# A change to a kernel

A Trainium2 kernel in raw Bass. Each change is traced through the code before it is run; then its result is given, and at the end why.

## The kernel

This version passes the check below.

~~~python
import concourse.bass as bass
from concourse import mybir
from contextlib import ExitStack
def adaln_rnn_moe_kernel(nc, x, cond, wx, wh, b, norm_scale, wg, bg, w1, b1, w2, b2, out):
    F32 = mybir.dt.float32
    F32R = mybir.dt.float32r
    U32 = mybir.dt.uint32
    ALU = mybir.AluOpType
    ACT = mybir.ActivationFunctionType
    AX = mybir.AxisListType
    N, T, D = x.shape
    E, H, I2 = w1.shape
    P = 128
    W = 512
    K = 4
    LIMIT, EPS = 7.0, 1e-05
    TL = P // N
    NT = N * T // P
    NG = 4
    EG = E // NG
    NP = E // 2
    HI, LO, HI2 = 0, 32, 64
    CHUNKS = [2, 2, 4]
    NC = len(CHUNKS)
    TILE0 = [sum(CHUNKS[:c]) for c in range(NC + 1)]
    EXPERTS = [W // (n * P) for n in CHUNKS]
    UNIT0 = [sum(E // r for r in EXPERTS[:c]) for c in range(NC + 1)]
    NU = UNIT0[NC]
    WARM, WARM_START, WARM_STEP = 512, 9, 2
    LAG = 3
    SUM_DEPTH = 5
    GROUP0 = list(range(CHUNKS[0])) + list(range(CHUNKS[0], NT + 1, 2))
    NQ = NT // 2
    PW = 2 * P
    STEP_SLOTS = 2
    W1_AT = 2
    HEAD = TL * CHUNKS[0]
    STATS = [None] + [(TL * 2 * (q + 1) - 1 - HEAD) // STEP_SLOTS + 1 for q in range(1, NQ)]
    RSTD, ROUTE, GATES, GATES_T = [[None] + [v + k for v in STATS[1:]] for k in (1, 2, 3, 4)]
    ROWS_OUT = [UNIT0[c + 1] + LAG + 2 for c in range(NC - 1)] + [None]
    ctx = ExitStack()
    with ctx:
        def sb(name, shape, dt=F32):
            return ctx.enter_context(nc.sbuf_tensor(name, shape, dt))
        def pb(name):
            return ctx.enter_context(nc.psum_tensor(name, [P, W], F32))
        def sem(name):
            return ctx.enter_context(nc.semaphore(name))
        rows = sb("rows", [N + 2, D])
        wx_sb = sb("wx_sb", [D, H])
        wh_sb = sb("wh_sb", [H, H])
        x_sb = sb("x_sb", [N, T, D])
        b1_sb = sb("b1_sb", [E, I2])
        wg_sb = sb("wg_sb", [H, E])
        bg_sb = sb("bg_sb", [P, E])
        b2_sb = sb("b2_sb", [HI2 + E, H])
        w1_sb = sb("w1_sb", [H, E, I2])
        w2_sb = sb("w2_sb", [P, E, H])
        warm = sb("warm", [P, WARM], mybir.dt.bfloat16)
        ident = sb("ident", [P, P])
        zeros = sb("zeros", [P, P])
        ones = sb("ones", [P, 1])
        neg_half = sb("neg_half", [P, 1])
        euler = sb("euler", [P, 2, K - 1])
        limit_col = sb("limit_col", [P, 1])
        iota_e = sb("iota_e", [P, E])
        pair_id = sb("pair_id", [P, E])
        select = sb("select", [P, E, P], F32R)
        wg_scaled = sb("wg_scaled", [H, E])
        b_col = sb("b_col", [P, 2])
        lim_b1a = sb("lim_b1a", [P, E])
        one_b1b = sb("one_b1b", [P, E])
        b2_hi = sb("b2_hi", [HI2 + E, H], F32R)
        b2_rows = sb("b2_rows", [P, H], F32R)
        w1_hi = sb("w1_hi", [H, E, 2, P], F32R)
        w1_lo = sb("w1_lo", [H, E, 2, P], F32R)
        w2_hi = sb("w2_hi", [P, E, H], F32R)
        w2_lo = sb("w2_lo", [P, E, H], F32R)
        xT = sb("xT", [D, NT * P])
        hT = sb("hT", [H, (T + 1) * N])
        xh = sb("xh", [H, NT * P])
        sq = sb("sq", [H, NT * P])
        xn = sb("xn", [H, NT * P])
        xn_hi = sb("xn_hi", [H, NT * P], F32R)
        xn_lo = sb("xn_lo", [H, NT * P], F32R)
        meansq = sb("meansq", [P, NT])
        rstd = sb("rstd", [P, NT])
        raw = sb("raw", [P, NT, E])
        logits = sb("logits", [P, NT, E])
        top = sb("top", [P, NT, 8])
        top_i = sb("top_i", [P, NT, 8], U32)
        top_f = sb("top_f", [P, NT, K])
        diff = sb("diff", [P, NT, K])
        expo = sb("expo", [P, NT, K])
        den = sb("den", [P, NT])
        inv = sb("inv", [P, NT])
        gate_k = sb("gate_k", [P, NT, K])
        hot = sb("hot", [P, NT, E, K])
        gate_sum = sb("gate_sum", [P, NT, E])
        gates = sb("gates", [P, NT, E])
        gate_parts = sb("gate_parts", [P, NT, P], F32R)
        gT = sb("gT", [P, NT * P], F32R)
        relu_a = sb("relu_a", [P, 2, W])
        swish = sb("swish", [P, 3, W])
        lin = sb("lin", [P, 2, W])
        act = sb("act", [P, 2, W])
        actg = sb("actg", [P, 3, W])
        act_hi = sb("act_hi", [P, SUM_DEPTH, W], F32R)
        act_lo = sb("act_lo", [P, SUM_DEPTH, W], F32R)
        yT = sb("yT", [P, NT * P])
        y_sb = sb("y_sb", [P, NT, D])
        psA = [pb("psA0"), pb("psA1")]
        psB = [pb("psB0"), pb("psB1")]
        psG, psY, psR, psM = pb("psG"), pb("psY"), pb("psR"), pb("psM")
        rows_loaded = sem("rows_loaded")
        x0_loaded = sem("x0_loaded")
        x_loaded = sem("x_loaded")
        wx_loaded = sem("wx_loaded")
        wh_loaded = sem("wh_loaded")
        b1_loaded = sem("b1_loaded")
        wg_loaded = sem("wg_loaded")
        bg_loaded = sem("bg_loaded")
        b2_loaded = sem("b2_loaded")
        w1_loaded = [sem(f"w1_loaded{g}") for g in range(NG)]
        w2_loaded = [sem(f"w2_loaded{g}") for g in range(NG)]
        warm_ready = sem("warm_ready")
        ident_ready = sem("ident_ready")
        consts_ready = sem("consts_ready")
        x_t = sem("x_t")
        xT_ready = sem("xT_ready")
        wg_ready = sem("wg_ready")
        b2_rows_ready = sem("b2_rows_ready")
        select_ready = sem("select_ready")
        w1_ready = sem("w1_ready")
        w1_hi_ready = sem("w1_hi_ready")
        w2_ready = sem("w2_ready")
        m_mm = sem("m_mm")
        m_read = sem("m_read")
        step_mm = sem("step_mm")
        step_done = sem("step_done")
        sq_ready = sem("sq_ready")
        xh_ready = sem("xh_ready")
        rstd_ready = sem("rstd_ready")
        xn_ready = sem("xn_ready")
        top_ready = sem("top_ready")
        index_ready = sem("index_ready")
        hot_ready = sem("hot_ready")
        parts_ready = sem("parts_ready")
        gT_ready = sem("gT_ready")
        a_mm = sem("a_mm")
        b_mm = sem("b_mm")
        g_mm = sem("g_mm")
        y_mm = sem("y_mm")
        relu_done = sem("relu_done")
        swish_done = sem("swish_done")
        lin_done = sem("lin_done")
        act_done = sem("act_done")
        actg_done = sem("actg_done")
        hi_done = sem("hi_done")
        lo_done = sem("lo_done")
        last_lo_done = sem("last_lo_done")
        yT_ready = sem("yT_ready")
        stored = sem("stored")
        dve_chain = sem("dve_chain")
        pool_chain = sem("pool_chain")
        block = ctx.enter_context(nc.Block())
        out_v = out.rearrange("n (j s) d -> s n j d", s=TL)
        w1_v = w1.rearrange("e h i -> h e i")
        w2_v = w2.rearrange("e i h -> i e h")
        def cols(c):
            return slice(TILE0[c] * P, TILE0[c + 1] * P)
        def hcols(c):
            return slice(N + TILE0[c] * P, N + TILE0[c + 1] * P)
        def tiles(c):
            return slice(TILE0[c], TILE0[c + 1])
        def group_tiles(g):
            return range(GROUP0[g], GROUP0[g + 1])
        def group_cols(g, at=0):
            return slice(at + GROUP0[g] * P, at + GROUP0[g + 1] * P)
        def last_group(c):
            return GROUP0.index(TILE0[c + 1]) - 1
        def pair_tiles(q):
            return range(2 * q, 2 * q + 2)
        def pair_group(q):
            return GROUP0.index(2 * q + 2) - 1
        def first_pair(c):
            return TILE0[c] // 2
        def unit(u):
            c = max(k for k in range(NC) if UNIT0[k] <= u)
            return c, (u - UNIT0[c]) * EXPERTS[c], EXPERTS[c]
        def part(c, k):
            return slice(k * CHUNKS[c] * P, (k + 1) * CHUNKS[c] * P)
        def width(u):
            c, e0, r = unit(u)
            return r * CHUNKS[c] * P
        def steps_at(u, slot):
            t = HEAD + STEP_SLOTS * u + slot
            return [t] if slot < STEP_SLOTS and t < T else []
        def step_psum(t):
            return psR[:, (t % TL) * N:(t % TL + 1) * N]
        def at(table, v):
            return [k for k, w in enumerate(table) if w is not None and w == v]
        def psM_turn(what):
            order = ["rows", "b1"] + [(k, g) for g in range(last_group(0) + 1) for k in ("stats", "rstd")]
            order.append(("gates", 0))
            later = []
            for q in range(1, NQ):
                g = pair_group(q)
                later += [(STATS[q], 1, ("stats", g)), (RSTD[q], 2, ("rstd", g)), (GATES_T[q], 3, ("gates", q))]
            later += [(ROWS_OUT[c], 4, ("out", c)) for c in range(NC - 1)]
            order += [k[2] for k in sorted(later, key=lambda k: k[:2])] + [("out", NC - 1)]
            return order.index(what) + 1
        @block.sync
        def _(sp):
            sp.dma_start(rows[0:N, :], cond).then_inc(rows_loaded, 16)
            sp.dma_start(x_sb[:, 0:TL, :], x[:, 0:TL, :]).then_inc(x0_loaded, 16)
            sp.dma_start(rows[N:N + 1, :], b.rearrange("(a n) -> a n", a=1)).then_inc(rows_loaded, 16)
            sp.dma_start(rows[N + 1:N + 2, :], norm_scale.rearrange("(a n) -> a n", a=1)).then_inc(rows_loaded, 16)
            sp.dma_start(x_sb[:, TL:T, :], x[:, TL:T, :]).then_inc(x_loaded, 16)
            sp.dma_start(wg_sb[:, :], wg).then_inc(wg_loaded, 16)
            for g in range(NG):
                ge = slice(g * EG, (g + 1) * EG)
                sp.dma_start(w1_sb[:, ge, :], w1_v[:, ge, :]).then_inc(w1_loaded[g], 16)
                if g == 0:
                    sp.dma_start(b1_sb[:, :], b1).then_inc(b1_loaded, 16)
                if g == 1:
                    sp.dma_start(bg_sb[:, :], bg.partition_broadcast(P)).then_inc(bg_loaded, 16)
                sp.dma_start(w2_sb[:, ge, :], w2_v[:, ge, :]).then_inc(w2_loaded[g], 16)
            for r in (HI, LO, HI2):
                sp.dma_start(b2_sb[r:r + E, :], b2).then_inc(b2_loaded, 16)
            for c in range(NC):
                sp.wait_ge(m_read, psM_turn(("out", c)))
                for s in range(TL):
                    sp.dma_start(out_v[s][:, tiles(c), :], y_sb[s * N:(s + 1) * N, tiles(c), :]).then_inc(stored, 16)
            sp.wait_ge(stored, 16 * TL * NC)
        @block.gpsimd
        def _(pool):
            chain = [0]
            def link(ins):
                chain[0] += 1
                ins.then_inc(pool_chain, 1)
                pool.wait_ge(pool_chain, chain[0])
            pool.dma_start(wx_sb[:, :], wx).then_inc(wx_loaded, 16)
            pool.dma_start(wh_sb[:, :], wh).then_inc(wh_loaded, 16)
            link(nc.gpsimd.memset(zeros[:, :], 0.0))
            nc.gpsimd.affine_select(out=ident[:, :], in_=zeros[:, :], compare_op=ALU.not_equal, fill=1.0, base=0,
                                    pattern=[[-1, P]], channel_multiplier=1).then_inc(ident_ready, 1)
            nc.gpsimd.memset(ones[:, :], 1.0)
            nc.gpsimd.memset(neg_half[:, :], -0.5)
            nc.gpsimd.memset(euler[:, :, :], 2.718281828459045)
            nc.gpsimd.memset(limit_col[:, :], LIMIT)
            nc.gpsimd.memset(expo[:, :, 0:1], 1.0)
            nc.gpsimd.iota(iota_e[:, :], pattern=[[1, E]], base=0, channel_multiplier=0,
                           allow_small_or_imprecise_dtypes=True)
            nc.gpsimd.memset(gate_parts[:, :, :].bitcast(F32), 0.0).then_inc(consts_ready, 1)
            pool.wait_ge(consts_ready, 1)
            def square(g):
                pool.wait_ge(step_done, TL * GROUP0[g + 1])
                h = hT[:, group_cols(g, N)]
                nc.gpsimd.tensor_tensor(sq[:, group_cols(g)], h, h, ALU.mult).then_inc(sq_ready, 1)
            def power_rstd(g):
                ts = group_tiles(g)
                pool.wait_ge(m_read, psM_turn(("stats", g)))
                nc.gpsimd.tensor_tensor(rstd[:, ts.start:ts.stop], meansq[:, ts.start:ts.stop],
                                        neg_half[:, :].to_broadcast([P, len(ts)]), ALU.pow).then_inc(rstd_ready, 1)
            def one_hot(q):
                ts = pair_tiles(q)
                tq = slice(ts.start, ts.stop)
                pool.wait_ge(top_ready, q + 1)
                link(nc.gpsimd.tensor_tensor(expo[:, tq, 1:K], euler[:, :, :], diff[:, tq, 1:K], ALU.pow))
                pool.wait_ge(index_ready, q + 1)
                for j in ts:
                    last = nc.gpsimd.tensor_tensor(hot[:, j, :, :], hot[:, j, :, :],
                                                   expo[:, j:j + 1, :].to_broadcast([P, E, K]), ALU.mult)
                last.then_inc(hot_ready, 1)
            def split_w2(p):
                pe_ = slice(2 * p, 2 * p + 2)
                pool.wait_ge(w2_loaded[2 * p // EG], 16)
                link(nc.gpsimd.tensor_copy(w2_hi[:, pe_, :], w2_sb[:, pe_, :]))
                nc.gpsimd.tensor_tensor(w2_lo[:, pe_, :], w2_sb[:, pe_, :], w2_hi[:, pe_, :].bitcast(F32),
                                        ALU.subtract).then_inc(w2_ready, 1)
            def add_residuals(q):
                qc = slice(q * PW, (q + 1) * PW)
                pool.wait_ge(step_done, 2 * TL * (q + 1))
                pool.wait_ge(xT_ready, 3)
                nc.gpsimd.tensor_tensor(xh[:, qc], xT[:, qc], hT[:, N + q * PW:N + (q + 1) * PW],
                                        ALU.add).then_inc(xh_ready, 1)
            split_w2(0)
            power_rstd(0)
            split_w2(1)
            power_rstd(1)
            split_w2(2)
            one_hot(0)
            for v in range(NU + 1):
                if 1 <= v <= NU - 1:
                    u = v - 1
                    pool.wait_ge(hi_done, u + 1)
                    if u >= SUM_DEPTH:
                        pool.wait_ge(y_mm, u - SUM_DEPTH + 1)
                    w = width(u)
                    nc.gpsimd.tensor_tensor(act_lo[:, u % SUM_DEPTH, 0:w], actg[:, u % 3, 0:w],
                                            act_hi[:, u % SUM_DEPTH, 0:w].bitcast(F32),
                                            ALU.subtract).then_inc(lo_done, 1)
                if v + 3 < NP:
                    split_w2(v + 3)
                for q in at(STATS, v + 1):
                    square(pair_group(q))
                for q in at(STATS, v):
                    power_rstd(pair_group(q))
                for q in at(ROUTE, v):
                    one_hot(q)
                for q in at(RSTD, v):
                    if q == 1:
                        add_residuals(0)
                    add_residuals(q)
        @block.scalar
        def _(acte):
            acte.wait_ge(ident_ready, 1)
            nc.scalar.activation(act[:, 0, 0:1], zeros[:, 0:1], ACT.Gelu_apprx_sigmoid)
            def tanh(t):
                acte.wait_ge(step_mm, t + 1)
                nc.scalar.activation(hT[:, (t + 1) * N:(t + 2) * N], step_psum(t), ACT.Tanh,
                                     bias=b_col[:, 0:1]).then_inc(step_done, 1)
            def w1_high(k):
                p, a = k // 2, k % 2
                pe_ = slice(2 * p, 2 * p + 2)
                acte.wait_ge(w1_loaded[2 * p // EG], 16)
                nc.scalar.activation(w1_hi[:, pe_, a, :], w1_sb[:, pe_, a::2], ACT.Copy).then_inc(w1_hi_ready, 1)
            def act_high(u):
                acte.wait_ge(actg_done, u + 1)
                if u >= SUM_DEPTH:
                    acte.wait_ge(y_mm, u - SUM_DEPTH + 1)
                w = width(u)
                nc.scalar.activation(act_hi[:, u % SUM_DEPTH, 0:w], actg[:, u % 3, 0:w], ACT.Copy).then_inc(hi_done, 1)
            acte.wait_ge(m_read, psM_turn("rows"))
            for t in range(HEAD):
                tanh(t)
                if W1_AT <= t:
                    w1_high(t - W1_AT)
            acte.wait_ge(consts_ready, 1)
            for k in range(HEAD - W1_AT, 2 * NP):
                w1_high(k)
            for u in range(NU):
                c, e0, r = unit(u)
                if u == 0:
                    acte.wait_ge(m_read, psM_turn("b1"))
                acte.wait_ge(a_mm, u + 1)
                if u >= 2:
                    acte.wait_ge(swish_done, u - 1)
                for k in range(r):
                    o = part(c, k)
                    last = nc.scalar.activation(relu_a[:, u % 2, o], psA[u % 2][:, o], ACT.Relu, scale=-1.0,
                                                bias=lim_b1a[:, e0 + k:e0 + k + 1])
                last.then_inc(relu_done, 1)
                for t in steps_at(u, 0):
                    tanh(t)
                acte.wait_ge(relu_done, u + 1)
                if u >= 3:
                    acte.wait_ge(act_done, u - 2)
                w = width(u)
                nc.scalar.activation(swish[:, u % 3, 0:w], relu_a[:, u % 2, 0:w], ACT.Gelu_apprx_sigmoid, scale=-1.0,
                                     bias=limit_col[:, :]).then_inc(swish_done, 1)
                for t in steps_at(u, 1):
                    tanh(t)
                if u >= 1:
                    act_high(u - 1)
                for t in steps_at(u, 2):
                    tanh(t)
            act_high(NU - 1)
        @block.vector
        def _(dve):
            chain = [0]
            def link(ins):
                chain[0] += 1
                ins.then_inc(dve_chain, 1)
                dve.wait_ge(dve_chain, chain[0])
            def square(g):
                dve.wait_ge(step_done, TL * GROUP0[g + 1])
                h = hT[:, group_cols(g, N)]
                nc.vector.tensor_tensor(sq[:, group_cols(g)], h, h, ALU.mult).then_inc(sq_ready, 1)
            def stats(g):
                ts = group_tiles(g)
                n = len(ts)
                dve.wait_ge(m_mm, psM_turn(("stats", g)))
                nc.vector.tensor_copy(raw[:, ts.start:ts.stop, :],
                                      psM[:, 16:16 + n * E].rearrange("p (j e) -> p j e", e=E))
                nc.vector.tensor_scalar(meansq[:, ts.start:ts.stop], psM[:, 0:n], 1.0 / H, EPS, ALU.mult,
                                        ALU.add).then_inc(m_read, 1)
            def normalise(g):
                m = psM_turn(("rstd", g))
                dve.wait_ge(m_mm, m)
                nc.vector.scalar_tensor_tensor(xn[:, group_cols(g)], hT[:, group_cols(g, N)], b_col[:, 1:2],
                                               psM[:, 0:len(group_tiles(g)) * P], ALU.mult, ALU.mult).then_inc(m_read, 1)
                dve.wait_ge(m_read, m)
                link(nc.vector.tensor_copy(xn_hi[:, group_cols(g)], xn[:, group_cols(g)]))
                nc.vector.tensor_tensor(xn_lo[:, group_cols(g)], xn[:, group_cols(g)],
                                        xn_hi[:, group_cols(g)].bitcast(F32), ALU.subtract).then_inc(xn_ready, 1)
            def route(q):
                ts = pair_tiles(q)
                tq = slice(ts.start, ts.stop)
                dve.wait_ge(rstd_ready, pair_group(q) + 1)
                for j in ts:
                    last = nc.vector.scalar_tensor_tensor(logits[:, j, :], raw[:, j, :], rstd[:, j:j + 1], bg_sb[:, :],
                                                          ALU.mult, ALU.add)
                link(last)
                for j in ts:
                    last = nc.vector.max(top[:, j, :], logits[:, j, :])
                link(last)
                nc.vector.tensor_tensor(diff[:, tq, :], top[:, tq, 0:K], top[:, tq, 0:1].to_broadcast([P, 2, K]),
                                        ALU.subtract).then_inc(top_ready, 1)
                for j in ts:
                    last = nc.vector.max_index(top_i[:, j, :], top[:, j, :], logits[:, j, :])
                link(last)
                link(nc.vector.tensor_copy(top_f[:, tq, :], top_i[:, tq, 0:K]))
                for j in ts:
                    last = nc.vector.tensor_tensor(
                        hot[:, j, :, :], iota_e[:, :].rearrange("p (e o) -> p e o", o=1).to_broadcast([P, E, K]),
                        top_f[:, j:j + 1, :].to_broadcast([P, E, K]), ALU.is_equal)
                last.then_inc(index_ready, 1)
            def make_gates(q):
                ts = pair_tiles(q)
                tq = slice(ts.start, ts.stop)
                dve.wait_ge(hot_ready, q + 1)
                nc.vector.tensor_reduce(gate_sum[:, tq, :], hot[:, tq, :, :], AX.X, ALU.add)
                link(nc.vector.tensor_reduce(den[:, tq], expo[:, tq, :], AX.X, ALU.add))
                link(nc.vector.reciprocal(inv[:, tq], den[:, tq]))
                link(nc.vector.tensor_tensor(
                    gates[:, tq, :], gate_sum[:, tq, :],
                    inv[:, tq].rearrange("p (j o) -> p j o", o=1).to_broadcast([P, 2, E]), ALU.mult))
                link(nc.vector.tensor_copy(
                    gate_parts[:, tq, :].rearrange("p j (a e) -> p j a e", a=P // HI2)[:, :, :, 0:E],
                    gates[:, tq, :].rearrange("p j (o e) -> p j o e", o=1).to_broadcast([P, 2, P // HI2, E])))
                nc.vector.tensor_tensor(gate_parts[:, tq, LO:LO + E], gates[:, tq, :],
                                        gate_parts[:, tq, HI:HI + E].bitcast(F32),
                                        ALU.subtract).then_inc(parts_ready, 1)
            def copy_gates(q):
                m = psM_turn(("gates", q))
                dve.wait_ge(m_mm, m)
                nc.vector.tensor_copy(gT[:, q * PW:(q + 1) * PW], psM[:, 0:PW]).then_inc(m_read, 1)
            def w1_low(p):
                pe_ = slice(2 * p, 2 * p + 2)
                for a in range(2):
                    dve.wait_ge(w1_hi_ready, 2 * p + a + 1)
                    last = nc.vector.tensor_tensor(w1_lo[:, pe_, a, :], w1_sb[:, pe_, a::2],
                                                   w1_hi[:, pe_, a, :].bitcast(F32), ALU.subtract)
                last.then_inc(w1_ready, 1)
            def round_b2():
                dve.wait_ge(b2_loaded, 48)
                for r in (HI, LO, HI2):
                    last = nc.vector.tensor_copy(b2_hi[r:r + E, :], b2_sb[r:r + E, :])
                link(last)
                nc.vector.tensor_copy(b2_rows[HI:HI + E, :], b2_sb[HI:HI + E, :])
                nc.vector.tensor_copy(b2_rows[LO:LO + E, :], b2_sb[LO:LO + E, :])
                nc.vector.tensor_tensor(b2_rows[HI2:HI2 + E, :], b2_sb[HI2:HI2 + E, :],
                                        b2_hi[HI2:HI2 + E, :].bitcast(F32), ALU.subtract).then_inc(b2_rows_ready, 1)
            def add_h(c):
                dve.wait_ge(y_mm, UNIT0[c + 1])
                dve.wait_ge(xh_ready, first_pair(c + 1))
                nc.vector.tensor_tensor(yT[:, cols(c)], xh[:, cols(c)], psY[:, 0:CHUNKS[c] * P],
                                        ALU.add).then_inc(yT_ready, 1)
            def copy_rows(c):
                m = psM_turn(("out", c))
                dve.wait_ge(m_mm, m)
                nc.vector.tensor_copy(y_sb[:, tiles(c), :], psM[:, 0:CHUNKS[c] * P]
                                      .rearrange("p (j d) -> p j d", d=D)).then_inc(m_read, 1)
            nc.vector.memset(warm[:, :], 0.0).then_inc(warm_ready, 1)
            nc.vector.memset(b2_rows[:, :].bitcast(F32), 0.0)
            dve.wait_ge(m_mm, psM_turn("rows"))
            nc.vector.tensor_copy(hT[:, 0:N], psM[:, 0:N])
            nc.vector.tensor_copy(b_col[:, :], psM[:, N:N + 2]).then_inc(m_read, 1)
            dve.wait_ge(x_t, 1)
            nc.vector.tensor_copy(xT[:, 0:P], psB[0][:, 0:P]).then_inc(xT_ready, 1)
            dve.wait_ge(m_read, psM_turn("rows"))
            dve.wait_ge(wg_loaded, 16)
            nc.vector.tensor_scalar(wg_scaled[:, :], wg_sb[:, :], b_col[:, 1:2], None, ALU.mult).then_inc(wg_ready, 1)
            dve.wait_ge(ident_ready, 1)
            link(nc.vector.tensor_tensor(pair_id[:, :], ident[:, HI:HI + E], ident[:, LO:LO + E], ALU.add))
            nc.vector.tensor_copy(select[:, :, :], pair_id[:, :].rearrange("p (e o) -> p e o", o=1)
                                  .to_broadcast([P, E, P])).then_inc(select_ready, 1)
            dve.wait_ge(m_mm, psM_turn("b1"))
            nc.vector.tensor_scalar(lim_b1a[:, :], psM[:, 0:E], -1.0, LIMIT, ALU.mult, ALU.add)
            nc.vector.tensor_scalar(one_b1b[:, :], psM[:, E:2 * E], 1.0, None, ALU.add).then_inc(m_read, 1)
            dve.wait_ge(x_t, 2)
            nc.vector.tensor_copy(xT[:, P:4 * P], psB[1][:, 0:3 * P]).then_inc(xT_ready, 1)
            w1_low(0)
            square(0)
            stats(0)
            normalise(0)
            dve.wait_ge(x_t, 3)
            nc.vector.tensor_copy(xT[:, 4 * P:NT * P], psG[:, 0:(NT - 4) * P]).then_inc(xT_ready, 1)
            square(1)
            w1_low(1)
            stats(1)
            dve.wait_ge(consts_ready, 1)
            dve.wait_ge(bg_loaded, 16)
            normalise(1)
            route(0)
            round_b2()
            w1_low(2)
            make_gates(0)
            w1_low(3)
            copy_gates(0)
            for v in range(NU + 1):
                for c in range(NC - 1):
                    if v == UNIT0[c + 1] + LAG:
                        add_h(c)
                for q in at(GATES_T, v - 1):
                    copy_gates(q)
                for c in at(ROWS_OUT, v - 1):
                    copy_rows(c)
                if v < NU:
                    c, e0, r = unit(v)
                    dve.wait_ge(b_mm, v + 1)
                    for k in range(r):
                        o = part(c, k)
                        last = nc.vector.tensor_scalar(lin[:, v % 2, o], psB[v % 2][:, o],
                                                       one_b1b[:, e0 + k:e0 + k + 1], LIMIT + 1.0, ALU.add, ALU.min)
                    last.then_inc(lin_done, 1)
                if 1 <= v <= NU:
                    u = v - 1
                    dve.wait_ge(g_mm, u + 1)
                    dve.wait_ge(act_done, u + 1)
                    if u >= 3:
                        dve.wait_ge(lo_done, u - 2)
                    w = width(u)
                    nc.vector.tensor_tensor(actg[:, u % 3, 0:w], act[:, u % 2, 0:w], psG[:, 0:w],
                                            ALU.mult).then_inc(actg_done, 1)
                if v < NU:
                    dve.wait_ge(lin_done, v + 1)
                    dve.wait_ge(swish_done, v + 1)
                    w = width(v)
                    nc.vector.scalar_tensor_tensor(act[:, v % 2, 0:w], lin[:, v % 2, 0:w], 1.0 - LIMIT,
                                                   swish[:, v % 3, 0:w], ALU.max, ALU.mult).then_inc(act_done, 1)
                if v + 4 < NP:
                    w1_low(v + 4)
                for q in at(STATS, v):
                    stats(pair_group(q))
                for q in at(RSTD, v):
                    normalise(pair_group(q))
                for q in at(ROUTE, v):
                    route(q)
                for q in at(GATES, v):
                    make_gates(q)
                if v == NU:
                    u = v - 1
                    dve.wait_ge(hi_done, u + 1)
                    nc.vector.tensor_tensor(act_lo[:, u % SUM_DEPTH, :], actg[:, u % 3, :],
                                            act_hi[:, u % SUM_DEPTH, :].bitcast(F32),
                                            ALU.subtract).then_inc(last_lo_done, 1)
            add_h(NC - 1)
            copy_rows(NC - 1)
        @block.tensor
        def _(pe):
            def turn(what):
                if psM_turn(what) > 1:
                    pe.wait_ge(m_read, psM_turn(what) - 1)
            def transpose_x(j, bank, k):
                for s in range(TL):
                    o = k * P + s * N
                    last = nc.tensor.transpose(bank[:, o:o + N], x_sb[:, j * TL + s, :], ident[0:N, 0:N])
                return last
            def step(t):
                if t:
                    pe.wait_ge(step_done, t)
                if t % TL == 0:
                    j = t // TL
                    pe.wait_ge(xT_ready, 1 if j == 0 else 2 if j < 4 else 3)
                    nc.tensor.matmul(psR[:, 0:P], wx_sb[:, :], xT[:, j * P:(j + 1) * P], start=True, stop=True,
                                     skip_group_check=True)
                nc.tensor.matmul(step_psum(t), wh_sb[:, :], hT[:, t * N:(t + 1) * N], start=False, stop=True,
                                 skip_group_check=True).then_inc(step_mm, 1)
            def stats(g):
                ts = group_tiles(g)
                pe.wait_ge(sq_ready, g + 1)
                turn(("stats", g))
                for k, j in enumerate(ts):
                    nc.tensor.matmul(psM[:, k:k + 1], sq[:, j * P:(j + 1) * P], ones[:, :], start=True, stop=True)
                for k, j in enumerate(ts):
                    last = nc.tensor.matmul(psM[:, 16 + k * E:16 + (k + 1) * E], hT[:, N + j * P:N + (j + 1) * P],
                                            wg_scaled[:, :], start=True, stop=True)
                last.then_inc(m_mm, 1)
            def lay_rstd(g):
                pe.wait_ge(rstd_ready, g + 1)
                turn(("rstd", g))
                for k, j in enumerate(group_tiles(g)):
                    last = nc.tensor.transpose(psM[:, k * P:(k + 1) * P], rstd[:, j:j + 1].to_broadcast([P, P]),
                                               ident[:, :])
                last.then_inc(m_mm, 1)
            def keep_warm(n):
                for _ in range(n):
                    nc.tensor.matmul(psA[1][:, 0:WARM], warm[:, 0:P], warm[:, 0:WARM], start=True, stop=True)
            def transpose_gates(q):
                pe.wait_ge(parts_ready, q + 1)
                turn(("gates", q))
                for k, j in enumerate(pair_tiles(q)):
                    last = nc.tensor.transpose(psM[:, k * P:(k + 1) * P], gate_parts[:, j, :].bitcast(F32),
                                               ident[:, :])
                last.then_inc(m_mm, 1)
            def up(u, a, bank, done):
                c, e0, r = unit(u)
                for k in range(r):
                    o = bank[:, part(c, k)]
                    for m, (w, x_part) in enumerate(((w1_hi, xn_hi), (w1_lo, xn_hi), (w1_hi, xn_lo))):
                        last = nc.tensor.matmul(o, w[:, e0 + k, a, :], x_part[:, cols(c)], start=(m == 0), stop=(m == 2))
                last.then_inc(done, 1)
            def lay_gates(u):
                c, e0, r = unit(u)
                n = CHUNKS[c] * P
                if u == UNIT0[c]:
                    pe.wait_ge(m_read, psM_turn(("gates", first_pair(c + 1) - 1)))
                if u >= 1:
                    pe.wait_ge(actg_done, u)
                for k in range(r):
                    last = nc.tensor.matmul(psG[:, k * n:(k + 1) * n], select[:, e0 + k, :], gT[:, cols(c)],
                                            start=True, stop=True)
                last.then_inc(g_mm, 1)
            def down(u):
                c, e0, r = unit(u)
                n = CHUNKS[c] * P
                if u == UNIT0[c]:
                    if c:
                        pe.wait_ge(yT_ready, c)
                    nc.tensor.matmul(psY[:, 0:n], b2_rows[:, :], gT[:, cols(c)], start=True, stop=False)
                if u < NU - 1:
                    pe.wait_ge(lo_done, u + 1)
                else:
                    pe.wait_ge(last_lo_done, 1)
                if c == 0:
                    pe.wait_ge(w2_ready, (e0 + r - 1) // 2 + 1)
                for k in range(r):
                    for m, (w, act_part) in enumerate(((w2_hi, act_hi), (w2_lo, act_hi), (w2_hi, act_lo))):
                        last = nc.tensor.matmul(psY[:, 0:n], w[:, e0 + k, :], act_part[:, u % SUM_DEPTH, part(c, k)],
                                                start=False, stop=(e0 + k == E - 1 and m == 2))
                last.then_inc(y_mm, 1)
            def transpose_out(c):
                pe.wait_ge(yT_ready, c + 1)
                turn(("out", c))
                for k in range(CHUNKS[c]):
                    j = TILE0[c] + k
                    last = nc.tensor.transpose(psM[:, k * P:(k + 1) * P], yT[:, j * P:(j + 1) * P], ident[:, :])
                last.then_inc(m_mm, 1)
            pe.wait_ge(warm_ready, 1)
            keep_warm(WARM_START)
            pe.wait_ge(ident_ready, 1)
            pe.wait_ge(rows_loaded, 48)
            nc.tensor.transpose(psM[:, 0:N + 2], rows[:, :], ident[0:N + 2, 0:N + 2]).then_inc(m_mm, 1)
            pe.wait_ge(x0_loaded, 16)
            transpose_x(0, psB[0], 0).then_inc(x_t, 1)
            pe.wait_ge(wx_loaded, 16)
            pe.wait_ge(wh_loaded, 16)
            pe.wait_ge(m_read, psM_turn("rows"))
            for t in range(HEAD):
                step(t)
                if t == 0:
                    pe.wait_ge(x_loaded, 16)
                if t < NT - 1:
                    last = transpose_x(t + 1, psB[1] if t < 3 else psG, t % 3 if t < 3 else t - 3)
                    if t in (2, NT - 2):
                        last.then_inc(x_t, 1)
                if t == 1:
                    pe.wait_ge(b1_loaded, 16)
                    turn("b1")
                    for a in range(2):
                        last = nc.tensor.transpose(psM[:, a * E:(a + 1) * E], b1_sb[:, a::2], ident[0:E, 0:E])
                    last.then_inc(m_mm, 1)
                if t == TL:
                    pe.wait_ge(consts_ready, 1)
                    pe.wait_ge(wg_ready, 1)
                    stats(0)
                if t == HEAD - 2:
                    lay_rstd(0)
            stats(1)
            keep_warm(WARM_STEP)
            lay_rstd(1)
            keep_warm(WARM_STEP)
            for v in range(NU + LAG):
                if v < NU:
                    c, e0, r = unit(v)
                    if c == 0:
                        pe.wait_ge(w1_ready, (e0 + r - 1) // 2 + 1)
                    if v == UNIT0[c]:
                        pe.wait_ge(xn_ready, last_group(c) + 1)
                    if v >= 2:
                        pe.wait_ge(relu_done, v - 1)
                    up(v, 0, psA[v % 2], a_mm)
                    for t in steps_at(v, 0):
                        step(t)
                    if v >= 2:
                        pe.wait_ge(lin_done, v - 1)
                    up(v, 1, psB[v % 2], b_mm)
                if v == 0:
                    transpose_gates(0)
                    pe.wait_ge(b2_rows_ready, 1)
                    pe.wait_ge(select_ready, 1)
                if 1 <= v <= NU:
                    lay_gates(v - 1)
                for t in steps_at(v, 1):
                    step(t)
                for q in at(STATS, v):
                    stats(pair_group(q))
                if v >= LAG:
                    down(v - LAG)
                for q in at(RSTD, v):
                    lay_rstd(pair_group(q))
                for q in at(GATES_T, v):
                    transpose_gates(q)
                for c in at(ROWS_OUT, v):
                    transpose_out(c)
            transpose_out(NC - 1)
_INS = ["x", "cond_1024", "L0_cond_Wx", "L0_cond_Wh", "L0_cond_b", "L0_ffn_norm_scale", "L0_ffn_wg", "L0_ffn_bg",
        "L0_ffn_w1", "L0_ffn_b1", "L0_ffn_w2", "L0_ffn_b2"]
def kernel(**inputs):
    import numpy as _np
    import concourse.bacc as _bacc
    from concourse import mybir as _mybir
    from concourse.bass_utils import run_bass_kernel_spmd as _run
    nc = _bacc.Bacc("TRN2", target_bir_lowering=False, num_devices=1)
    arrays, args = {}, []
    for name in _INS:
        a = _np.ascontiguousarray(inputs[name])
        arrays[f"in_{name}"] = a
        args.append(nc.dram_tensor(f"in_{name}", a.shape, _mybir.dt.from_np(a.dtype), kind="ExternalInput").ap())
    out = nc.dram_tensor("out", inputs["x"].shape, _mybir.dt.float32, kind="ExternalOutput").ap()
    adaln_rnn_moe_kernel(nc, *args, out)
    r = _run(nc, [arrays], core_ids=[0])
    return r.results[0]["out"]
~~~

## The check

Each version is built for the chip and then run in the instruction-level simulator with its race detector on. The run must end, and the outputs must be finite and agree with the reference within bounds. A version can fail by a data race, a semaphore race, a deadlock, NaN or inf, wrong values, a read of memory that it has not written, or a refusal by the build. The simulator fills memory that was never written with NaN and refuses most reads of bytes that still belong to an earlier tile.

## Change 1, to the kernel above

~~~diff
--- before.py
+++ after.py
@@ -30,6 +30,7 @@
     LAG = 3
     SUM_DEPTH = 5
     GROUP0 = list(range(CHUNKS[0])) + list(range(CHUNKS[0], NT + 1, 2))
+    XW_TILES = W // P
     NQ = NT // 2
     PW = 2 * P
     STEP_SLOTS = 2
@@ -37,7 +38,7 @@
     HEAD = TL * CHUNKS[0]
     STATS = [None] + [(TL * 2 * (q + 1) - 1 - HEAD) // STEP_SLOTS + 1 for q in range(1, NQ)]
     RSTD, ROUTE, GATES, GATES_T = [[None] + [v + k for v in STATS[1:]] for k in (1, 2, 3, 4)]
-    ROWS_OUT = [UNIT0[c + 1] + LAG + 2 for c in range(NC - 1)] + [None]
+    ROWS_OUT = [UNIT0[c + 1] + LAG + 3 for c in range(NC - 1)] + [None]
     ctx = ExitStack()
     with ctx:
         def sb(name, shape, dt=F32):
@@ -133,6 +134,7 @@
         select_ready = sem("select_ready")
         w1_ready = sem("w1_ready")
         w1_hi_ready = sem("w1_hi_ready")
+        w2_hi_ready = sem("w2_hi_ready")
         w2_ready = sem("w2_ready")
         m_mm = sem("m_mm")
         m_read = sem("m_read")
@@ -197,7 +199,8 @@
             t = HEAD + STEP_SLOTS * u + slot
             return [t] if slot < STEP_SLOTS and t < T else []
         def step_psum(t):
-            return psR[:, (t % TL) * N:(t % TL + 1) * N]
+            k = t % (TL * XW_TILES)
+            return psR[:, k * N:(k + 1) * N]
         def at(table, v):
             return [k for k, w in enumerate(table) if w is not None and w == v]
         def psM_turn(what):
@@ -206,7 +209,7 @@
             later = []
             for q in range(1, NQ):
                 g = pair_group(q)
-                later += [(STATS[q], 1, ("stats", g)), (RSTD[q], 2, ("rstd", g)), (GATES_T[q], 3, ("gates", q))]
+                later += [(STATS[q], 1, ("stats", g)), (RSTD[q], 1, ("rstd", g)), (GATES_T[q], 3, ("gates", q))]
             later += [(ROWS_OUT[c], 4, ("out", c)) for c in range(NC - 1)]
             order += [k[2] for k in sorted(later, key=lambda k: k[:2])] + [("out", NC - 1)]
             return order.index(what) + 1
@@ -254,10 +257,6 @@
                            allow_small_or_imprecise_dtypes=True)
             nc.gpsimd.memset(gate_parts[:, :, :].bitcast(F32), 0.0).then_inc(consts_ready, 1)
             pool.wait_ge(consts_ready, 1)
-            def square(g):
-                pool.wait_ge(step_done, TL * GROUP0[g + 1])
-                h = hT[:, group_cols(g, N)]
-                nc.gpsimd.tensor_tensor(sq[:, group_cols(g)], h, h, ALU.mult).then_inc(sq_ready, 1)
             def power_rstd(g):
                 ts = group_tiles(g)
                 pool.wait_ge(m_read, psM_turn(("stats", g)))
@@ -273,10 +272,9 @@
                     last = nc.gpsimd.tensor_tensor(hot[:, j, :, :], hot[:, j, :, :],
                                                    expo[:, j:j + 1, :].to_broadcast([P, E, K]), ALU.mult)
                 last.then_inc(hot_ready, 1)
-            def split_w2(p):
+            def w2_low(p):
+                pool.wait_ge(w2_hi_ready, p + 1)
                 pe_ = slice(2 * p, 2 * p + 2)
-                pool.wait_ge(w2_loaded[2 * p // EG], 16)
-                link(nc.gpsimd.tensor_copy(w2_hi[:, pe_, :], w2_sb[:, pe_, :]))
                 nc.gpsimd.tensor_tensor(w2_lo[:, pe_, :], w2_sb[:, pe_, :], w2_hi[:, pe_, :].bitcast(F32),
                                         ALU.subtract).then_inc(w2_ready, 1)
             def add_residuals(q):
@@ -285,12 +283,12 @@
                 pool.wait_ge(xT_ready, 3)
                 nc.gpsimd.tensor_tensor(xh[:, qc], xT[:, qc], hT[:, N + q * PW:N + (q + 1) * PW],
                                         ALU.add).then_inc(xh_ready, 1)
-            split_w2(0)
             power_rstd(0)
-            split_w2(1)
             power_rstd(1)
-            split_w2(2)
+            w2_low(0)
             one_hot(0)
+            w2_low(1)
+            w2_low(2)
             for v in range(NU + 1):
                 if 1 <= v <= NU - 1:
                     u = v - 1
@@ -301,12 +299,10 @@
                     nc.gpsimd.tensor_tensor(act_lo[:, u % SUM_DEPTH, 0:w], actg[:, u % 3, 0:w],
                                             act_hi[:, u % SUM_DEPTH, 0:w].bitcast(F32),
                                             ALU.subtract).then_inc(lo_done, 1)
-                if v + 3 < NP:
-                    split_w2(v + 3)
-                for q in at(STATS, v + 1):
-                    square(pair_group(q))
                 for q in at(STATS, v):
                     power_rstd(pair_group(q))
+                if v + 3 < NP:
+                    w2_low(v + 3)
                 for q in at(ROUTE, v):
                     one_hot(q)
                 for q in at(RSTD, v):
@@ -326,6 +322,13 @@
                 pe_ = slice(2 * p, 2 * p + 2)
                 acte.wait_ge(w1_loaded[2 * p // EG], 16)
                 nc.scalar.activation(w1_hi[:, pe_, a, :], w1_sb[:, pe_, a::2], ACT.Copy).then_inc(w1_hi_ready, 1)
+            def w2_high(p):
+                pe_ = slice(2 * p, 2 * p + 2)
+                acte.wait_ge(w2_loaded[2 * p // EG], 16)
+                nc.scalar.activation(w2_hi[:, pe_, :], w2_sb[:, pe_, :], ACT.Copy).then_inc(w2_hi_ready, 1)
+            def square(g):
+                acte.wait_ge(step_done, TL * GROUP0[g + 1])
+                nc.scalar.activation(sq[:, group_cols(g)], hT[:, group_cols(g, N)], ACT.Square).then_inc(sq_ready, 1)
             def act_high(u):
                 acte.wait_ge(actg_done, u + 1)
                 if u >= SUM_DEPTH:
@@ -335,11 +338,17 @@
             acte.wait_ge(m_read, psM_turn("rows"))
             for t in range(HEAD):
                 tanh(t)
-                if W1_AT <= t:
-                    w1_high(t - W1_AT)
+                if t == TL:
+                    square(0)
+                elif t == HEAD - 1:
+                    square(1)
+                elif W1_AT <= t:
+                    w1_high(t - W1_AT - (t > TL))
             acte.wait_ge(consts_ready, 1)
-            for k in range(HEAD - W1_AT, 2 * NP):
+            for k in range(HEAD - W1_AT - 2, 2 * NP):
                 w1_high(k)
+                if k >= 2 * NP - 3:
+                    w2_high(k - 2 * NP + 3)
             for u in range(NU):
                 c, e0, r = unit(u)
                 if u == 0:
@@ -362,10 +371,12 @@
                                      bias=limit_col[:, :]).then_inc(swish_done, 1)
                 for t in steps_at(u, 1):
                     tanh(t)
+                for q in at(STATS, u + 1):
+                    square(pair_group(q))
                 if u >= 1:
                     act_high(u - 1)
-                for t in steps_at(u, 2):
-                    tanh(t)
+                if u + 3 < NP:
+                    w2_high(u + 3)
             act_high(NU - 1)
         @block.vector
         def _(dve):
@@ -374,10 +385,6 @@
                 chain[0] += 1
                 ins.then_inc(dve_chain, 1)
                 dve.wait_ge(dve_chain, chain[0])
-            def square(g):
-                dve.wait_ge(step_done, TL * GROUP0[g + 1])
-                h = hT[:, group_cols(g, N)]
-                nc.vector.tensor_tensor(sq[:, group_cols(g)], h, h, ALU.mult).then_inc(sq_ready, 1)
             def stats(g):
                 ts = group_tiles(g)
                 n = len(ts)
@@ -483,12 +490,10 @@
             dve.wait_ge(x_t, 2)
             nc.vector.tensor_copy(xT[:, P:4 * P], psB[1][:, 0:3 * P]).then_inc(xT_ready, 1)
             w1_low(0)
-            square(0)
             stats(0)
             normalise(0)
             dve.wait_ge(x_t, 3)
             nc.vector.tensor_copy(xT[:, 4 * P:NT * P], psG[:, 0:(NT - 4) * P]).then_inc(xT_ready, 1)
-            square(1)
             w1_low(1)
             stats(1)
             dve.wait_ge(consts_ready, 1)
@@ -516,6 +521,8 @@
                         last = nc.vector.tensor_scalar(lin[:, v % 2, o], psB[v % 2][:, o],
                                                        one_b1b[:, e0 + k:e0 + k + 1], LIMIT + 1.0, ALU.add, ALU.min)
                     last.then_inc(lin_done, 1)
+                for q in at(STATS, v):
+                    stats(pair_group(q))
                 if 1 <= v <= NU:
                     u = v - 1
                     dve.wait_ge(g_mm, u + 1)
@@ -531,12 +538,10 @@
                     w = width(v)
                     nc.vector.scalar_tensor_tensor(act[:, v % 2, 0:w], lin[:, v % 2, 0:w], 1.0 - LIMIT,
                                                    swish[:, v % 3, 0:w], ALU.max, ALU.mult).then_inc(act_done, 1)
+                for q in at(RSTD, v):
+                    normalise(pair_group(q))
                 if v + 4 < NP:
                     w1_low(v + 4)
-                for q in at(STATS, v):
-                    stats(pair_group(q))
-                for q in at(RSTD, v):
-                    normalise(pair_group(q))
                 for q in at(ROUTE, v):
                     route(q)
                 for q in at(GATES, v):
@@ -559,14 +564,16 @@
                     o = k * P + s * N
                     last = nc.tensor.transpose(bank[:, o:o + N], x_sb[:, j * TL + s, :], ident[0:N, 0:N])
                 return last
+            def x_wx(j, n):
+                pe.wait_ge(xT_ready, 1 if j == 0 else 2 if j < XW_TILES else 3)
+                k = j % XW_TILES
+                nc.tensor.matmul(psR[:, k * P:(k + n) * P], wx_sb[:, :], xT[:, j * P:(j + n) * P], start=True,
+                                 stop=True, skip_group_check=True)
             def step(t):
                 if t:
                     pe.wait_ge(step_done, t)
-                if t % TL == 0:
-                    j = t // TL
-                    pe.wait_ge(xT_ready, 1 if j == 0 else 2 if j < 4 else 3)
-                    nc.tensor.matmul(psR[:, 0:P], wx_sb[:, :], xT[:, j * P:(j + 1) * P], start=True, stop=True,
-                                     skip_group_check=True)
+                if t == XW_TILES * TL:
+                    x_wx(XW_TILES, NT - XW_TILES)
                 nc.tensor.matmul(step_psum(t), wh_sb[:, :], hT[:, t * N:(t + 1) * N], start=False, stop=True,
                                  skip_group_check=True).then_inc(step_mm, 1)
             def stats(g):
@@ -649,6 +656,7 @@
             pe.wait_ge(wx_loaded, 16)
             pe.wait_ge(wh_loaded, 16)
             pe.wait_ge(m_read, psM_turn("rows"))
+            x_wx(0, 1)
             for t in range(HEAD):
                 step(t)
                 if t == 0:
@@ -663,11 +671,13 @@
                     for a in range(2):
                         last = nc.tensor.transpose(psM[:, a * E:(a + 1) * E], b1_sb[:, a::2], ident[0:E, 0:E])
                     last.then_inc(m_mm, 1)
-                if t == TL:
+                if t == TL - 1:
+                    x_wx(1, XW_TILES - 1)
+                if t == TL + 1:
                     pe.wait_ge(consts_ready, 1)
                     pe.wait_ge(wg_ready, 1)
                     stats(0)
-                if t == HEAD - 2:
+                if t == HEAD - 1:
                     lay_rstd(0)
             stats(1)
             keep_warm(WARM_STEP)
@@ -685,9 +695,13 @@
                     up(v, 0, psA[v % 2], a_mm)
                     for t in steps_at(v, 0):
                         step(t)
+                    for q in at(STATS, v):
+                        stats(pair_group(q))
                     if v >= 2:
                         pe.wait_ge(lin_done, v - 1)
                     up(v, 1, psB[v % 2], b_mm)
+                    for q in at(RSTD, v):
+                        lay_rstd(pair_group(q))
                 if v == 0:
                     transpose_gates(0)
                     pe.wait_ge(b2_rows_ready, 1)
@@ -696,12 +710,8 @@
                     lay_gates(v - 1)
                 for t in steps_at(v, 1):
                     step(t)
-                for q in at(STATS, v):
-                    stats(pair_group(q))
                 if v >= LAG:
                     down(v - LAG)
-                for q in at(RSTD, v):
-                    lay_rstd(pair_group(q))
                 for q in at(GATES_T, v):
                     transpose_gates(q)
                 for c in at(ROWS_OUT, v):
~~~

### Trace

**Step 1. The diff in order.**
- `XW_TILES = W // P` = 4: new constant.
- `ROWS_OUT` moves one trip later (`LAG + 3`): psM, `m_mm`, `m_read`.
- New semaphore `w2_hi_ready`.
- `step_psum` spans four tiles of psR.
- `psM_turn`: the rstd sort key goes from 2 to 1.
- Pool: `square` removed; `split_w2` becomes `w2_low`; order changed.
- ACT: `w2_high` and `square` added; `w1_high` renumbered; dead slot 2 removed.
- DVE: `square` removed; `stats` and `normalise` moved within a trip.
- PE: `x_wx` added; `step` changed; head placements moved; `stats` and `lay_rstd` moved inside `if v < NU`.

**Step 2. Sizes.** Shapes are not printed. CHUNKS gives NT = 8. N = 32, TL = 4, T = 32, E = 16 fit the code and serve as a working case: HEAD = 8, NP = 8, UNIT0 = [0, 8, 16, 32], NU = 32. GROUP0 = [0,1,2,4,6,8]. STATS = 4, 8, 12; RSTD = 5, 9, 13; GATES_T = 8, 12, 16; ROWS_OUT = 14, 22.

**Step 3. Do psM turns still match issue order?** Sorted: stats2 (8), rstd2 (9), stats3 (10), gates1 (11), rstd3 (12), stats4 (13), gates2 (14), rstd4 (15), out0 (16), gates3 (17), out1 (18), out2 (19). PE issues stats2 at v=4, rstd2 at 5, stats3 then gates1 at 8, rstd3 at 9, stats4 then gates2 at 12, rstd4 at 13, out0 at 14, gates3 at 16, out1 at 22. DVE reads in that order: `copy_gates(1)` tops v=9 before `normalise(3)`, and `copy_rows(0)` runs at 15. The orders agree.

**Step 4. Can the moved PE blocks deadlock?** At v=4, `stats(2)` needs `sq_ready` 3. ACT issues `square(2)` at u=3 after `tanh(15)`, whose matmul is in PE trip 3. It also needs `m_read` 7, which is `copy_gates(0)` before the DVE loop. At v=5, `lay_rstd(2)` precedes `lay_gates(4)` and needs `rstd_ready` 3 from Pool trip 4. Pool first needs `hi_done` 4, hence `actg_done` 4, hence `g_mm` 4, which is `lay_gates(3)` in PE trip 4. At v=9, `lay_rstd(3)` needs `m_read` 11, read at the top of DVE trip 9 from a PE trip 8 transpose. Trip 13 repeats this with 14. No wait points forward.

**Step 5. The head.** `stats(0)` at t=5 needs `sq_ready` 1, issued by ACT after `tanh(4)`. `lay_rstd(0)` at t=7 needs Pool's `power_rstd(0)`, after DVE `stats(0)`. `w1_high` gets k=0,1 at t=2,3, then `square(0)`, then k=2,3 at t=5,6, then `square(1)`; the later range starts at 8-2-2 = 4. No index is skipped or repeated. DVE `w1_low(0)` needs `w1_hi_ready` 2, met at t=3.

**Step 6. The w2 split.** ACT issues `w2_high` 0,1,2 at k=13,14,15, then u+3 = 3..7 at u=0..4. Pool's `w2_low(p)` waits `w2_hi_ready` p+1 and then increments `w2_ready`. PE reads `w2_hi` after `w2_ready`, so ACT's write is ordered through Pool. In trip 4, Pool needs eight highs, which ACT supplies at u=4. The ACT preloop waits only on loads, so Pool's `w2_low(0)` before `one_hot(0)` makes no cycle. Copy from SBUF to an F32R tile is the form `w1_high` uses, and its operands have the same engine and memories.

**Step 7. Removed DVE squares: who orders `normalise` after the tanh writes of hT?** ACT `square` waits `step_done`, PE `stats` waits `sq_ready`, DVE `stats` waits `m_mm`. The chain covers every group. `square` itself carries `acte.wait_ge(step_done, TL * GROUP0[g + 1])`: 4, 8, 16, 24, 32, each met by earlier ACT work. `Square` is among the functions the Trainium skill lists in its ScalarE page.

**Step 8. psR values.** `x_wx(0, 1)` writes columns 0:128 with start=True, and steps 0..3 accumulate there. `x_wx(1, 3)` writes 128:512; per the Trainium skill's PSUM page the start clears the bank's bits but leaves data, so step 3's result survives. Steps 4..15 then add on set bits. At t=16, `x_wx(4, 4)` rewrites 0:512, exactly one 2 KiB bank, and steps 16..31 reuse k = 0..15. A middle step, t=9, takes k=9, columns 288:320, in tile 2's product. The values are right when accesses do not collide.

**Step 9. What orders each psR write against ACT's psR read?**
At t=16, `step` waits `step_done` 16 first, so `tanh(15)` is over when `x_wx(4, 4)` writes. `x_wx(0, 1)` comes before any reader.

At t=3 the PE stream is: `step(3)` (waits `step_done` 3, increments `step_mm` to 4), `transpose_x(4, psG, 0)`, then `if t == TL - 1: x_wx(1, XW_TILES - 1)`. ACT's `tanh(3)` waits `step_mm` 4 and reads psR columns 96:128. Inside `x_wx` the only wait is `pe.wait_ge(xT_ready, ... 2 ...)`. The wait for `step_done` 4 stands in `step(4)`, after `x_wx`.

**Step 10. Could `xT_ready` 2 imply `tanh(3)` indirectly?** DVE posts it after `m_mm` 2 (t=1), `x_t` 2 (t=2) and its constants. None depends on `step_done` 4; DVE's first wait on ACT weights, `w1_low(0)`, comes after the post. The intervening transposes write psG and wait on nothing from ACT. So the matmul into psR[:, 128:512] and the activation's read of psR[:, 96:128] are unordered. The columns differ, but bank and partitions are the same. The PSUM page says a TensorE write against a ScalarE read of one bank and quadrant collides even at disjoint columns, and must be guarded by bank. The old `step` placed its projection after `pe.wait_ge(step_done, t)`, which closed this.

**Step 11. Other banks.** psG: `lay_gates(0)` follows DVE's copy through gates0. psA, psB and psY keep their waits. psM keeps its turns. No second conflict appears.

**Step 12. Weighing.** Turns, semaphore counts, the w2 chain and the values all hold. The one fault is the unordered same-bank pair in psR at t = TL - 1, a bank conflict. It is open in the working case, since `x_wx(1, ...)` follows `step(TL - 1)` without a wait for its tanh. The remaining doubt is whether the detector compares banks or only bytes; by bytes the version would pass. The forecast is a data race on psR.

Verdict before the run: it fails with a data race (chance of passing: 34 in 100).

### Result

The version failed with a data race.

~~~text
PsumBankConflict: PSUM bank conflict (core 0): PE WRITE(psR) and the earlier Activation READ(psR) both use PSUM bank 6, partitions 0-31, and nothing orders them: the earlier instruction is Activation instruction #6 and engine PE is only synchronized with Activation instructions through #4.
Prior Instruction I-268 : ACT Activation wait:S[step_mm]>=4 out=[dt.float32@hT_set+128:[[1056, 128], [1, 32]]] in=[dt.float32@psR_set+96:[[512, 128], [1, 32]], dt.float32@b_col_set:[[2, 128], [1, 1]], 1, 0] func=ActivationFunctionType.Tanh  update:S[step_done]++1
Current Instruction I-1271 :  PE Matmult wait:S[xT_ready]>=2 out=[dt.float32@psR_set+128:[[512, 128], [1, 384]]] in=[dt.float32@xT_set+128:[[1024, 128], [1, 384]], dt.float32@wx_sb_set:[[128, 128], [1, 128]]] start_tensor_calc=True stop_tensor_calc=True tile_size=(128, 128) tile_position=(0, 0) 
~~~

## Trying a fix

Steps 9 and 10 found this. The message's PE write to psR+128, 384 columns wide, waiting for `xT_ready` 2, is `x_wx(1, XW_TILES - 1)`; the read of psR+96 at `step_mm` 4 is `tanh(3)`. A repair can make PE wait for `step_done` of `TL` before that matmul.

~~~diff
--- before.py
+++ after.py
@@ -673,4 +673,5 @@
                     last.then_inc(m_mm, 1)
                 if t == TL - 1:
+                    pe.wait_ge(step_done, TL)
                     x_wx(1, XW_TILES - 1)
                 if t == TL + 1:
~~~

The added wait puts `tanh(3)` before the wide projection. It cannot deadlock: `step(3)` has already been issued, and ACT before that tanh needs only earlier steps and loads. The next wait of `step(4)` asks for the same count, so no count shifts. The other projection, `x_wx(XW_TILES, NT - XW_TILES)`, already follows its wait. The remaining risk is a second fault in the moved statistics, the ACT squares or the w2 split. Chance of passing: 88 in 100.

The patched version passed the check.

The run confirms that the wait ends the race and lets the kernel finish; the patched version was not run on a chip. It cures the fault: the wide projection can no longer overlap `tanh(3)`, and the change otherwise stays. The forecast's "needs only earlier steps and loads" is false: ACT also waits for `ident_ready` and for `m_read` at the `"rows"` turn. Neither depends on the added wait.

## Why change 1 failed

The deciding rule comes from the message and the Trainium skill's PSUM page: accesses by two engines to one bank and quadrant need an order, even at disjoint columns. From its second projection on, the earlier kernel projected only after `pe.wait_ge(step_done, t)`. A chip would be exposed as well: the page measures an error notification and mostly wrong read data when such accesses overlap. Whether this pair overlaps on silicon was not run.

The trace in hindsight. The trace's forecast was right, and steps 9 and 10 decided it.

Recounting the psM turns, the head indices, the `w2_high` counts and the `step_done` thresholds gives the same numbers. One sentence of step 6 is too broad: before its unit loop ACT waits not only on loads but also on `ident_ready`, `m_read`, `step_mm`, `step_done` and `consts_ready`. None of these depends on Pool's `w2_low(0)`, so the conclusion that there is no cycle stands.

The result settles step 12's doubt: the checker compares banks, not only bytes. The tensor rows in the message (1056 for hT, 1024 for xT) confirm T = 32 and N = 32 in step 2. E = 16 there stays an assumption, and the finding does not rest on it. The pass of the patched version agrees with steps 11 and 12, which found no second conflict. The low confidence came from the checker's granularity alone; the check's own text lists a data race and does not name a PSUM bank conflict.

To carry over. When a matmul is hoisted above a wait, check that every earlier read or write by another engine of the same PSUM bank and quadrant is still ordered before it, directly or through a chain of waits. Disjoint columns do not order the two.
